# A change to a kernel

A Trainium2 kernel in raw Bass for eight cores. Each change is traced through the code before it is run; then its result is given, and at the end why.

## The inputs

The reference program's inputs, by name, type and shape, before any split over the cores:

~~~text
x: float32 [4, 256, 128]
ctx_1024: float32 [4, 512, 128]
L0_attn_wq: float32 [128, 8, 128]
L0_attn_wk: float32 [128, 8, 128]
L0_attn_wv: float32 [128, 8, 128]
L0_attn_wo: float32 [8, 128, 128]
L0_xattn_cos: float32 [512, 32]
L0_xattn_sin: float32 [512, 32]
L0_xattn_ln_lat_g: float32 [128]
L0_xattn_ln_lat_b: float32 [128]
L0_xattn_ln_ctx_g: float32 [128]
L0_xattn_ln_ctx_b: float32 [128]
L0_xattn_Wq: float32 [128, 1024]
L0_xattn_Wkv: float32 [128, 2048]
L0_xattn_Wo: float32 [1024, 128]
L0_xattn_bo: float32 [128]
L0_ffn_ln1_w: float32 [128]
L0_ffn_ln1_b: float32 [128]
L0_ffn_ln2_w: float32 [128]
L0_ffn_ln2_b: float32 [128]
L0_ffn_Wqkv: float32 [128, 384]
L0_ffn_bqkv: float32 [384]
L0_ffn_Wo: float32 [128, 128]
L0_ffn_bo: float32 [128]
L0_ffn_gate_W: float32 [128, 8]
L0_ffn_fc1_w: float32 [8, 512, 128]
L0_ffn_fc1_b: float32 [8, 512]
L0_ffn_fc2_w: float32 [8, 128, 512]
L0_ffn_fc2_b: float32 [8, 128]
~~~

## The kernel

This version passes the check below. Parts that the changes do not touch are left out, as marked.

~~~python
from collections import namedtuple
from contextlib import ExitStack
import numpy as np
import concourse.bass as bass
from concourse import mybir
F32 = mybir.dt.float32
F32R = mybir.dt.float32r
BF16 = mybir.dt.bfloat16
U32 = mybir.dt.uint32
ALU = mybir.AluOpType
ACT = mybir.ActivationFunctionType
AX = mybir.AxisListType
CORES = 8
P = 128
D = 128
B, S = 4, 256
NT = S // P
SC = 512
CT = SC // P
AH = 8
XH, XD = 16, 64
XQ = XH // 4
XS = 2 * XQ
FH, FD = 16, 8
FG = FH // 4
E, FF = 8, 512
FT = FF // P
EPS = 1e-5
MASKED = -1e30
CLIP_LO, CLIP_HI = float(np.exp(np.float32(-11.0))), float(np.exp(np.float32(11.0)))
C_ID, C_MASK, C_IOTA, C_LOW = 0, P, 3 * P, 3 * P + E
N_CONST = C_LOW + 2
V_CTX, V_LAT, V_LN1, V_LN2, V_BQ, V_BK = 0, 2, 4, 6, 8, 8 + FG
N_VEC = V_BK + FG
W1, W2, WB = 0, FF, 2 * FF
N_EXP = 2 * FF + FT
Norm = namedtuple("Norm", "raw stats eps rstd out stat mv r n")
Norm2 = namedtuple("Norm2", "sum raw stats eps rstd out first stat mv v r")
def wait(eng, sem, n):
    if n > 0:
        eng.wait_ge(sem, n)
def build_program(nc, a, out):
    with ExitStack() as ctx:
        build(nc, ctx, a, out)
def build(nc, ctx, a, out):
    def sb(name, shape, dt=F32):
        return ctx.enter_context(nc.sbuf_tensor(name, shape, dt))
    def sem(name):
        return ctx.enter_context(nc.semaphore(name))
    def sems(text):
        return [sem(n) for n in text.split()]
    PS = ctx.enter_context(nc.psum_tensor("PS", [P, 8, 512], F32))
    def bank(i):
        return PS[:, i, :]
    def mm3(pe, o, w_hi, w_lo, m_hi, m_lo, start=True, stop=True):
        pe.matmul(o, w_hi, m_hi, start=start, stop=False)
        pe.matmul(o, w_hi, m_lo, start=False, stop=False)
        return pe.matmul(o, w_lo, m_hi, start=False, stop=stop)
    def keep_clock(pe, n, o):
        for _ in range(n):
            pe.matmul(o, idle[:, 0:P], idle[:], start=True, stop=True)
# ... lines 62 to 112 left out
    OT = v_sb[:].rearrange("p t (u n) -> p (t u) n", n=S)
# ... lines 114 to 123 left out
    fmx, fden, frd = (sb(n, [P, 2, 4]) for n in ("fmx", "fden", "frd"))
    foT, frT = sb("foT", [P, 2, P]), sb("frT", [P, 2, P])
    gate_w = sb("gate_w", [P, E])
    fc2_b = sb("fc2_b", [E, D])
# ... lines 128 to 144 left out
    LATE = 16 * 8
    def norm_of(name, n):
        return Norm(*(sem(f"{name}_{s}") for s in ("raw", "stats", "eps", "rstd", "out")),
                    sb(f"{name}_stat", [P, n, 6]), sb(f"{name}_mv", [P, n, 2]),
                    sb(f"{name}_r", [P, n]), n)
    def norm2_of(name):
        return Norm2(*(sem(f"{name}_{s}") for s in ("sum", "raw", "stats", "eps", "rstd", "out", "first")),
                     sb(f"{name}_stat", [P, NT, 6]), sb(f"{name}_mv", [P, NT, 2]),
                     sb(f"{name}_v", [P, 2, NT]), sb(f"{name}_r", [P, 2, NT]))
    ln_c, ln_3, ln_o = (norm_of(*x) for x in (("lnc", CT), ("ln3", 1), ("lno", 1)))
    ln_1, ln_2 = norm2_of("ln1"), norm2_of("ln2")
    def ln_stats(dve, ln, src):
        for t in range(ln.n):
            dve.bn_stats(ln.stat[:, t, :], src[:, t, :]).then_inc(ln.raw, 1)
        for t in range(ln.n):
            dve.wait_ge(ln.raw, t + 1)
            dve.bn_aggr(ln.mv[:, t, :], ln.stat[:, t, :]).then_inc(ln.stats, 1)
        dve.wait_ge(ln.stats, ln.n)
        dve.tensor_scalar(ln.r[:], ln.mv[:, :, 1], EPS, None, ALU.add).then_inc(ln.eps, 1)
    def ln_rstd(pool, ln):
        pool.wait_ge(ln.eps, 1)
        pool.tensor_tensor(ln.r[:], ln.r[:], half[:, 0:ln.n], ALU.pow).then_inc(ln.rstd, 1)
    def ln_apply(dve, ln, src, dst):
        dve.wait_ge(ln.rstd, 1)
        for t in range(ln.n):
            dve.tensor_scalar(dst[:, t, :], src[:, t, :], ln.mv[:, t, 0:1], ln.r[:, t:t + 1],
                              ALU.subtract, ALU.mult).then_inc(ln.out, 1)
    def ln2_stats(dve, ln, src):
        for t in range(NT):
            dve.wait_ge(ln.sum, t + 1)
            dve.bn_stats(ln.stat[:, t, :], src[:, t, :]).then_inc(ln.raw, 1)
        for t in range(NT):
            dve.wait_ge(ln.raw, t + 1)
            dve.bn_aggr(ln.mv[:, t, :], ln.stat[:, t, :]).then_inc(ln.stats, 1)
        dve.wait_ge(ln.stats, NT)
        dve.tensor_scalar(ln.v[:, 0, :], ln.mv[:, :, 1], 1.0 + EPS, EPS * EPS, ALU.mult, ALU.add).then_inc(ln.eps, 1)
        dve.tensor_scalar(ln.v[:, 1, :], ln.mv[:, :, 1], EPS, None, ALU.add).then_inc(ln.eps, 1)
    def ln2_rstd(pool, ln, i):
        pool.wait_ge(ln.eps, i + 1)
        pool.tensor_tensor(ln.r[:, i, :], ln.v[:, i, :], half[:, 0:NT], ALU.pow).then_inc(ln.rstd, 1)
    def ln2_apply(dve, ln, i, src, dst, tiles, done):
        dve.wait_ge(ln.rstd, i + 1)
        for t in range(tiles):
            dve.tensor_scalar(dst[:, t, :], src[:, t, :], ln.mv[:, t, 0:1], ln.r[:, i, t:t + 1],
                              ALU.subtract, ALU.mult).then_inc(done, 1)
# ... lines 190 to 199 left out
    f_wq, f_qb, f_lb, f_T, f_act, f_QK, f_V, f_hid, f_std, f_zero, f_vsb, m2_x2b = sems(
        "f_wq f_qb f_lb f_T f_act f_QK f_V f_hid f_std f_zero f_vsb m2_x2b")
    g_S, g_max, g_exp, g_rd, g_R, g_rT, g_PT, g_pTa, g_pTv, g_O, g_oT, g_Y = sems(
        "g_S g_max g_exp g_rd g_R g_rT g_PT g_pTa g_pTv g_O g_oT g_Y")
    d_x3, d_res, d_T, d_nT, d_G, d_gl, d_top, d_ti, d_tf, d_w, d_e, d_one, d_g, d_gT, d_gTs, d_B = sems(
        "d_x3 d_res d_T d_nT d_G d_gl d_top d_ti d_tf d_w d_e d_one d_g d_gT d_gTs d_B")
    e_H, e_gelu, e_Y, e_acc = sems("e_H e_gelu e_Y e_acc")
    KV = [("key", 0, 0), ("key", 0, 1), ("key", 1, 0), ("key", 1, 1), ("value", 0, 0), ("value", 0, 1),
          ("value", 0, 2), ("key", 2, 0), ("value", 0, 3), ("key", 2, 1), ("value", 1, 0), ("value", 1, 1),
          ("key", 3, 0), ("value", 1, 2), ("key", 3, 1), ("value", 1, 3)]
    KV_BANK = [2] * 7 + [7, 0, 1, 2, 0, 7, 0, 2, 5]
    KV_MID = {3: 0, 8: 6, 9: 8}
    KV_END = {3: 1, 4: 2, 5: 3, 6: 4, 7: 5, 8: 7, 9: 9}
    KV_NORM, KV_LATE = range(10, 15), range(15, 16)
    KV_DVE = [j for j, (kind, n, _) in enumerate(KV) if kind == "key" and n >= 2]
    KV_ACT = [j for j in range(len(KV)) if j not in KV_DVE]
    XK, XV = 0, 1024
    XW_CHUNKS = [XK, XK + 512, XV, XV + 512]
    POOL_ROPE = {4: ((0, 0), (0, 1)), 5: ((0, 2),), 6: ((0, 3), (0, 4)), 7: ((0, 5), (1, 0)), 8: ((1, 1),),
                 9: ((1, 2), (1, 3))}
    POOL_XW = {1: 0, 3: 1, 5: 2, 8: 3}
    JOINED = 2
    SUM_ORDER = (0, 2, 1, 3)
    def rotated(n):
        return 2 * SUM_ORDER.index(n) + 2
    def out_bank(n):
        return (7, 2)[n % 2]
    def query_place(n, part):
        return (1 - part, 0) if n == 0 else (1, part * S)
    def kv_columns(j):
        kind, n, part = KV[j]
        return slice(XK + 256 * n + P * part, XK + 256 * n + P * part + P) if kind == "key" else \
            slice(XV + 512 * n, XV + 512 * n + 512)
    IDLE_START, IDLE_ROPE, IDLE_LN2, IDLE_T, IDLE_S, IDLE_LN3 = 5, 6, 10, 3, 6, 8
    QK_BANK = (0, 1, 2, 7)
    def factors_place(g):
        return (7, (g + 1) * P) if g < FG - 1 else (3, 0)
    def xw_step(k):
        return {3: 1, 4: 2, 6: 3}.get(k)
    with nc.Block() as block:
# ... lines 240 to 242 left out
            def aw_part(c):
                sp.dma_start(aw[:, c * 512:(c + 1) * 512], a["a_w"][c]).then_inc(in_aw[c], 16)
            def xw_part(c):
                cs = slice(c * 512, c * 512 + 512)
                sp.dma_start(xw[:, cs], a["x_w"][:, cs]).then_inc(in_xw[c], 16)
            def wvo_part(g):
                sp.dma_start(awvo[:, g], a["a_wvo"][g]).then_inc(in_wvo[g], 16)
# ... lines 250 to 280 left out
        def _(pe):
            QK, CB, SB, PT, YB, WV = 0, 2, 3, 5, 6, 7
            def drained(j):
                if j in KV_DVE:
                    pe.wait_ge(x_kprod, KV_DVE.index(j) + 1)
                else:
                    pe.wait_ge(x_kvout, KV_ACT.index(j) + 1)
# ... lines 288 to 305 left out
            def value_output_weights(g):
                pe.wait_ge(in_wvo[g], 16)
                wait(pe, a_vsb, 2 * g)
                for j in range(4):
                    last = pe.matmul(PS[:, WV, j * P:(j + 1) * P], awvo[:, g, 0, j, :], awvo[:, g, 1, j, :],
                                     start=True, stop=True)
                last.then_inc(a_W, 1)
            pe.wait_ge(p_idle, 1)
            keep_clock(pe, IDLE_START, bank(YB))
            def head_scores(u):
                pe.wait_ge(p_mask, 2)
                pe.wait_ge(a_sum, u + 1)
                wait(pe, a_prob, 2 * u - 2)
                s = PS[:, SB + u % 2, 0:3 * P]
                q, kk = rot[:, u % 2, 0, 0:S], rot[:, u % 2, 0, S:2 * S]
                pe.matmul(s, ident16[:], mask16[:, 0:3, :], start=True, stop=False, skip_group_check=True)
                pe.matmul(s[:, 0:S], q[:, 0:P], kk, start=False, stop=False, skip_group_check=True)
                pe.matmul(s[:, S:3 * P], q[:, P:S], kk[:, P:S], start=False, stop=True,
                          skip_group_check=True).then_inc(a_S, 1)
            def head_values(g, t):
                pe.wait_ge(p_xT, 2)
                pe.wait_ge(a_wvlo, g + 1)
                wait(pe, a_vsb, 2 * g + t)
                ts = slice(t * P, (t + 1) * P)
                mm3(pe, bank(WV), xT_hi[:, ts], xT_lo[:, ts], wvo_hi[:], wvo_lo[:]).then_inc(a_V, 1)
            def head_rows(u):
                pe.wait_ge(in_xT, 16)
                pe.wait_ge(in_aw[u // 2], 16)
                wait(pe, a_rot, u - 1)
                for j in range(2):
                    ws = slice(u * 256 + j * P, u * 256 + j * P + P)
                    last = pe.matmul(PS[:, QK + u % 2, j * S:(j + 1) * S], aw[:, ws], xT[:], start=True, stop=True)
                last.then_inc(a_qk, 1)
            head_rows(0)
            head_rows(1)
            keep_clock(pe, IDLE_ROPE, bank(YB))
            for k in range(1, AH + 4):
                if k == 1:
                    head_scores(0)
                    value_output_weights(0)
                u = k + 1
                if u < AH:
                    head_rows(u)
                if k == 1:
                    pe.wait_ge(ln_c.out, CT)
                    for t in range(CT):
                        last = pe.transpose(PS[:, CB, t * P:(t + 1) * P], ctx_tok[:, t, :], ident)
                    last.then_inc(c_T, 1)
                if k == 4:
                    value_output_weights(1)
                u = k - 3
                if 0 <= u < AH:
                    pe.wait_ge(a_prob, 2 * u + 2)
                    wait(pe, a_pT, u)
                    for j in range(3):
                        last = pe.transpose(PS[:, PT, j * P:(j + 1) * P],
                                            prob[:, u % 2, j * P:(j + 1) * P], ident)
                    last.then_inc(a_PT, 1)
                u = k - 4
                if 0 <= u < AH:
                    pe.wait_ge(a_pT, u + 1)
                    pe.wait_ge(a_vsb, 2 * (u // 4) + 2)
                    hs = slice(u * D, (u + 1) * D)
                    for j, (i, t) in enumerate(((0, 0), (0, 1), (1, 1))):
                        last = pe.matmul(PS[:, YB, i * D:(i + 1) * D], pT[:, u % 2, j * P:(j + 1) * P],
                                         v_sb[:, t, hs], start=(u == 0 and j == 0),
                                         stop=(u == AH - 1 and j > 0), skip_group_check=True)
                    last.then_inc(a_PV, 1)
                if k in (3, 6, 7):
                    head_values(k // 6, k % 6 % 3)
                if k in KV_MID:
                    kv_tile(KV_MID[k])
                u = k - 1
                if 1 <= u < AH:
                    head_scores(u)
                if k == 3:
                    head_values(0, 1)
                if k in KV_END:
                    kv_tile(KV_END[k])
            YB, QB, SB = 0, 1, 3
            for j in KV_NORM:
                kv_tile(j)
            drained(9)
            for t in range(NT):
                pe.wait_ge(ln_1.out, t + 1)
                last = pe.transpose(PS[:, QB, t * P:(t + 1) * P], norm[:, t, :], ident)
            last.then_inc(l_T, 1)
            for j in KV_LATE:
                kv_tile(j)
            def queries(n):
                pe.wait_ge(l_act, 1)
                pe.wait_ge(in_late, LATE)
                wait(pe, x_qT, 2 * n)
                wait(pe, x_rd, n - 2)
                for part in range(2):
                    w = (2 * n + part) * P
                    b, c = query_place(n, part)
                    if (n, part) == (0, 1):
                        drained(13)
                    pe.matmul(PS[:, b, c:c + S], xwq[:, w:w + P], lT[:],
                              start=True, stop=True, skip_group_check=True).then_inc(x_Q, 1)
            def scores(s):
                n, j = s // 2, s % 2
                pe.wait_ge(x_ksum, rotated(n))
                if s == 0:
                    pe.wait_ge(l_res, 1)
                    drained(KV_LATE[0])
                wait(pe, x_exp, 2 * s)
                for c in range(2):
                    ks = slice((2 * j + c) * P, (2 * j + c + 1) * P)
                    for part in range(2):
                        pe.wait_ge(x_qT, 2 * n + 1 + part)
                        for i in range(4):
                            r = slice(32 * i, 32 * i + 32)
                            last = pe.matmul(PS[:, SB + i, c * S:(c + 1) * S], kT[r, n, part, ks],
                                             qS[r, n % 2, part * S:(part + 1) * S], start=(part == 0),
                                             stop=(part == 1), skip_group_check=True)
                last.then_inc(x_S, 1)
            def denominators(n):
                pe.wait_ge(x_ones, 1)
                pe.wait_ge(x_qT, 2 * min(n + 2, XQ - 1) + 2)
                wait(pe, x_rd, n)
                if n < JOINED:
                    pe.wait_ge(x_s1, 2 * n + 2)
                else:
                    pe.wait_ge(x_s2, 4 * n + 2)
                for i in range(4):
                    last = pe.matmul(PS[32 * i:32 * i + 32, QB, 0:S], ones[:], xs[:, n % 2, i, :],
                                     start=True, stop=(n < JOINED), skip_group_check=True)
                if n < JOINED:
                    pass
                elif n < XQ - 1:
                    pe.wait_ge(x_s2, 4 * n + 4)
                    for i in range(4):
                        last = pe.matmul(PS[32 * i:32 * i + 32, QB, 0:S], ones[:], xs_b[:, i, :],
                                         start=False, stop=True, skip_group_check=True)
                else:
                    pe.wait_ge(x_clip, 2 * XS)
                    for c in range(2):
                        for i in range(4):
                            last = pe.matmul(PS[32 * i:32 * i + 32, QB, 0:S], ones[:], xp[:, 1, i, c, :],
                                             start=False, stop=(c == 1), skip_group_check=True)
                last.then_inc(x_D, 1)
            def values(s):
                n, j = s // 2, s % 2
                pe.wait_ge(x_clip, 2 * s + 2)
                pe.wait_ge(x_kvout, len(KV_ACT))
                pe.wait_ge(x_kprod, len(KV_DVE))
                wait(pe, x_on, 2 * n - 2)
                for c in range(2):
                    for part in range(2):
                        for i in range(4):
                            last = pe.matmul(PS[32 * i:32 * i + 32, out_bank(n), part * S:(part + 1) * S],
                                             xv[:, 2 * j + c, 4 * n + i, part, :], xp[:, s % 2, i, c, :],
                                             start=(j == 0 and c == 0 and part == 0), stop=(j == 1 and c == 1),
                                             skip_group_check=True)
                last.then_inc(x_O, 1)
            def outputs(n):
                pe.wait_ge(x_kvout, len(KV_ACT))
                for part in range(2):
                    u = 2 * n + part
                    pe.wait_ge(x_on, u + 1)
                    for t in range(NT):
                        last = pe.matmul(PS[:, YB, t * D:(t + 1) * D], OT[:, u, t * P:(t + 1) * P], x_wo[:, u, :],
                                         start=(u == 0 and t == 0), stop=(u == 2 * XQ - 1), skip_group_check=True)
                last.then_inc(x_Y, 1)
            queries(0)
            for s in range(XS + 1):
                if s < XS:
                    scores(s)
                if s == 0:
                    queries(1)
                if s in (3, 5):
                    denominators((s - 3) // 2)
                if s == XS:
                    denominators(XQ - 1)
                if s > 0:
                    values(s - 1)
                if s % 2 == 0 and s >= 4:
                    outputs(s // 2 - 2)
                if s in (2, 4):
                    queries(s // 2 + 1)
                if s == XS - 2:
                    denominators(XQ - 2)
            outputs(XQ - 1)
            TB, VB, SB, PT, OB, YB = 7, 2, 3, 0, 2, 7
            keep_clock(pe, IDLE_LN2, bank(TB))
            for t in range(NT):
                pe.wait_ge(ln_2.out, t + 1)
                last = pe.transpose(PS[:, TB, t * P:(t + 1) * P], norm[:, t, :], ident)
            last.then_inc(f_T, 1)
            keep_clock(pe, IDLE_T, bank(QK_BANK[0]))
            def group(g):
                pe.wait_ge(f_act, 1)
                pe.wait_ge(f_wq, 1)
                pe.matmul(PS[:, QK_BANK[g], 0:P], f_wqk[:, g * P:(g + 1) * P], fT[:, 0:P], start=True, stop=True)
                pe.matmul(PS[:, QK_BANK[g], P:3 * P], f_wqk[:, (FG + g) * P:(FG + g + 1) * P], fT[:],
                          start=True, stop=True).then_inc(f_QK, 1)
            def group_scores(g, p):
                pe.wait_ge(f_std, g + 1)
                wait(pe, g_exp, 4 * (g - 1) + 2 * p + 2)
                for hh in (2 * p, 2 * p + 1):
                    pe.matmul(PS[:, SB + hh, 0:S], ident16[:], mask16[:, 0:2, :], start=True, stop=False,
                              skip_group_check=True)
                for hh in (2 * p, 2 * p + 1):
                    r = slice(32 * hh, 32 * hh + 32)
                    last = pe.matmul(PS[:, SB + hh, 0:S], f_st[r, g, 0:P], f_st[r, g, P:3 * P],
                                     start=False, stop=True, skip_group_check=True)
                last.then_inc(g_S, 1)
            def group_probs(g, p):
                wait(pe, (g_pTa, g_pTv)[p], g)
                pe.wait_ge(f_std, p + 1)
                pe.wait_ge(g_exp, 4 * g + 2 * p + 2)
                for j in range(4):
                    last = pe.transpose(PS[:, PT + p, j * P:(j + 1) * P],
                                        fs[:, g % 2, 2 * p + j // 2, (j % 2) * P:(j % 2 + 1) * P], ident)
                last.then_inc(g_PT, 1)
            for g in range(FG):
                group(g)
            def group_factors(g):
                pe.wait_ge(f_std, FG)
                pe.wait_ge(g_rd, g + 1)
                for hh in range(4):
                    b, c = factors_place(g)
                    last = pe.matmul(PS[32 * hh:32 * hh + 32, b, c:c + P],
                                     frd[:, g % 2, hh:hh + 1].to_broadcast([P, 32]), ident,
                                     start=(g in (0, FG - 1)), stop=True, skip_group_check=True)
                last.then_inc(g_R, 1)
            def group_outputs(g):
                pe.wait_ge(f_vsb, 1)
                pe.wait_ge(f_std, FG)
                wait(pe, g_oT, g)
                for hh in range(4):
                    pe.wait_ge((g_pTa, g_pTv)[hh // 2], g + 1)
                    for t in range(NT):
                        last = pe.matmul(PS[32 * hh:32 * hh + 32, OB, 0:P], fv[:, t, 4 * g + hh, :],
                                         fpT[:, g % 2, 2 * hh + t, :], start=(t == 0), stop=(t == NT - 1),
                                         skip_group_check=True)
                last.then_inc(g_O, 1)
            for k in range(FG + 3):
                for p in range(2):
                    if k < FG and (k < 2 or p == 1):
                        group_scores(k, p)
                    if k == FG and p == 1:
                        group_outputs(FG - 2)
                    if 0 <= k - 1 < FG:
                        group_probs(k - 1, p)
                if k == 0:
                    keep_clock(pe, IDLE_S, bank(PT))
                if 2 <= k + 1 < FG:
                    group_scores(k + 1, 0)
                if k == 1:
                    pe.wait_ge(f_std, 3)
                    for t in range(NT):
                        last = pe.matmul(PS[:, VB, t * D:(t + 1) * D], fT[:, t * P:(t + 1) * P], f_wv[:],
                                         start=True, stop=True)
                    last.then_inc(f_V, 1)
                g = k - 3
                if 0 <= g < FG:
                    pe.wait_ge(g_oT, g + 1)
                    pe.wait_ge(g_rT, min(g + 2, FG - 1))
                    pe.matmul(PS[:, YB, 0:D], foT[:, g % 2, :], f_wo[:, g, :], start=False,
                              stop=(g == FG - 1), skip_group_check=True).then_inc(g_Y, 1)
                if 0 <= k - 1 < FG:
                    group_factors(k - 1)
                g = k - 2
                if 0 <= g < FG and k != FG:
                    group_outputs(g)
            HB, EB, GB, TB, BB = 0, (2, 3, 7), 4, 5, 6
            keep_clock(pe, IDLE_LN3, bank(TB))
            pe.wait_ge(ln_3.out, 1)
            pe.transpose(PS[:, TB, 0:P], n3[:, 0, :], ident).then_inc(d_T, 1)
            keep_clock(pe, IDLE_T, bank(HB))
            pe.wait_ge(d_nT, 1)
            pe.wait_ge(in_ex, 16 * E)
            for k in range(E + 1):
                if k < E:
                    wait(pe, e_gelu, FT * (k - 1))
                    for f in range(FT):
                        last = pe.matmul(PS[:, HB + k % 2, f * P:(f + 1) * P],
                                         experts[:, k, W1 + f * P:W1 + (f + 1) * P], nT[:], start=True, stop=True)
                    last.then_inc(e_H, 1)
                if k == 0:
                    pe.matmul(PS[:, GB, 0:E], nT[:], gate_w[:], start=True, stop=True).then_inc(d_G, 1)
                if k == 2:
                    pe.wait_ge(d_g, 3)
                    pe.transpose(PS[0:E, TB, 0:P], gates[:], ident).then_inc(d_gT, 1)
                e = k - 1
                if e >= 0:
                    if e >= 3:
                        pe.wait_ge(e_acc, e - 1)
                    for f in range(FT):
                        pe.wait_ge(e_gelu, FT * e + f + 1)
                        last = pe.matmul(PS[:, EB[e % 3], 0:D], hT[:, e % 2, f, :],
                                         experts[:, e, W2 + f * D:W2 + (f + 1) * D],
                                         start=(f == 0), stop=(f == FT - 1))
                    last.then_inc(e_Y, 1)
                if k == 2:
                    pe.wait_ge(d_gTs, 1)
                    pe.matmul(PS[:, BB, 0:D], gT[:], fc2_b[:], start=True, stop=True).then_inc(d_B, 1)
        @block.scalar
        def _(act):
            act.wait_ge(p_half, 1)
            act.activation(warm[:], half[:], ACT.Exp).then_inc(p_warm, 1)
            act.dma_start(vec[:], a["vec"]).then_inc(in_vec, 16)
            def high_xw(c):
                cs = slice(XW_CHUNKS[c], XW_CHUNKS[c] + 512)
                act.wait_ge(in_xw[XW_CHUNKS[c] // 512], 16)
                act.copy(xw_hi[:, cs], xw[:, cs]).then_inc(x_whi, 1)
            act.wait_ge(in_const, 16)
            act.copy(ident16[:], ident).then_inc(p_mask, 1)
            for j in (0, 2):
                last = act.copy(mask16[:, j:j + 2, :].rearrange("p a b -> p (a b)"),
                                const[:, C_MASK:C_MASK + 2 * P])
            last.then_inc(p_mask, 1)
            def kv_out(j):
                kind, n, st = KV[j]
                if j in KV_DVE:
                    return
                act.wait_ge(x_kv, j + 1)
                if kind == "key":
                    act.copy(kT[:, n, st, :], bank(KV_BANK[j])).then_inc(x_kvout, 1)
                else:
                    act.copy(xv[:, st, 8 * n:8 * n + 8, :, :],
                             bank(KV_BANK[j]).rearrange("p (h a d) -> p h a d", h=8, a=2)).then_inc(x_kvout, 1)
            CB, SB, PT, WV = 2, 3, 5, 7
            def high_wvo(g):
                act.wait_ge(a_W, g + 1)
                act.copy(wvo_hi[:], bank(WV)).then_inc(a_wvhi, 1)
            def value_copy(g, t):
                act.wait_ge(a_V, 2 * g + t + 1)
                act.copy(v_sb[:, t, g * 512:(g + 1) * 512], bank(WV)).then_inc(a_vsb, 1)
            high_xw(0)
            act.wait_ge(c_off, 1)
            for t in range(CT):
                act.activation(ctx_tok[:, t, :], ctx_tok[:, t, :], ACT.Identity, bias=c_shift[:, t:t + 1],
                               scale=ln_c.r[:, t:t + 1]).then_inc(ln_c.out, 1)
            for k in range(2, AH + 3):
                u = k - 2
                if 0 <= u < AH:
                    act.wait_ge(a_max, u + 1)
                    for i in range(2):
                        cols = slice(S * i, S + P * i)
                        act.activation(PS[:, SB + u % 2, cols], PS[:, SB + u % 2, cols], ACT.Exp,
                                       bias=nmax[:, u % 2, i:i + 1], accum_out=den[:, u % 2, i:i + 1])\
                           .then_inc(a_exp, 1)
                u = k - 3
                if 0 <= u < AH:
                    act.wait_ge(a_PT, u + 1)
                    wait(act, a_PV, u - 1)
                    act.copy(pT[:, u % 2, :], PS[:, PT, 0:3 * P]).then_inc(a_pT, 1)
                if k == 4:
                    high_wvo(1)
                if k in (3, 6, 7):
                    value_copy(k // 6, k % 6 % 3)
                if k == 2:
                    high_wvo(0)
                    act.wait_ge(c_T, 1)
                    act.wait_ge(in_vec, 16)
                    act.activation(cT[:], bank(CB), ACT.Identity, bias=vec[:, V_CTX + 1:V_CTX + 2],
                                   scale=vec[:, V_CTX:V_CTX + 1]).then_inc(c_act, 1)
                    act.wait_ge(c_act, 1)
                    act.copy(cT_hi[:], cT[:]).then_inc(c_hi, 1)
                if k in KV_MID:
                    kv_out(KV_MID[k])
                if k == 3:
                    value_copy(0, 1)
                if k in KV_END:
                    kv_out(KV_END[k])
                if xw_step(k) is not None:
                    high_xw(xw_step(k))
            QB, SB = 1, 3
            for j in KV_NORM:
                kv_out(j)
            def queries_copy(n, parts):
                act.wait_ge(x_Q, 2 * n + parts.stop)
                wait(act, x_S, 2 * n - 2)
                w = (parts.stop - parts.start) * S
                b, c = query_place(n, parts.start)
                act.copy(qS[:, n % 2, parts.start * S:parts.stop * S], PS[:, b, c:c + w])\
                    .then_inc(x_qT, parts.stop - parts.start)
            act.wait_ge(l_T, 1)
            act.activation(lT[:], PS[:, QB, 0:S], ACT.Identity, bias=vec[:, V_LAT + 1:V_LAT + 2],
                           scale=vec[:, V_LAT:V_LAT + 1]).then_inc(l_act, 1)
            for j in KV_LATE:
                kv_out(j)
            queries_copy(0, slice(0, 1))
            queries_copy(0, slice(1, 2))
            for s in range(XS):
                for m in range(2):
                    act.wait_ge(x_S, s + 1)
                    wait(act, x_O, s - 1)
                    if s >= 2:
                        act.wait_ge(x_s2, 2 * (s - 2) + m + 1)
                    act.activation(xp[:, s % 2, 2 * m:2 * m + 2, :, :].rearrange("p i c n -> p (i c n)"),
                                   PS[:, SB + 2 * m:SB + 2 * m + 2, :].rearrange("p a n -> p (a n)"),
                                   ACT.Exp, scale=XD ** -0.5).then_inc(x_exp, 1)
                if s == 0:
                    queries_copy(1, slice(0, 2))
                if s in (2, 4):
                    queries_copy(s // 2 + 1, slice(0, 2))
            TB, SB, PT, OB = 7, 3, 0, 2
            act.wait_ge(f_T, 1)
            act.activation(fT[:], PS[:, TB, 0:S], ACT.Identity, bias=vec[:, V_LN1 + 1:V_LN1 + 2],
                           scale=vec[:, V_LN1:V_LN1 + 1]).then_inc(f_act, 1)
            def high(g):
                act.wait_ge(f_lb, 2)
                act.wait_ge(f_QK, g + 1)
                for j, cols in enumerate((slice(0, P), slice(P, 3 * P))):
                    act.activation(f_hi[:, g, cols], PS[:, QK_BANK[g], cols], ACT.Identity,
                                   bias=low_bias[:, j, g:g + 1], scale=const[:, C_LOW + j:C_LOW + j + 1])\
                       .then_inc(f_hid, 1)
            for g in range(FG - 1):
                high(g)
            for k in range(FG + 1):
                for p in range(2):
                    if k < FG:
                        for hh in (2 * p, 2 * p + 1):
                            act.wait_ge(g_max, 2 * k + p + 1)
                            wait(act, g_PT, 2 * (k - 1))
                            wait(act, g_rd, k - 1)
                            act.activation(fs[:, k % 2, hh, :], PS[:, SB + hh, 0:S], ACT.Exp,
                                           bias=fmx[:, k % 2, hh:hh + 1], accum_out=fden[:, k % 2, hh:hh + 1])\
                               .then_inc(g_exp, 1)
                    g = k - 1
                    if p == 0 and 0 <= g < FG:
                        act.wait_ge(g_PT, 2 * g + 1)
                        wait(act, g_O, g - 1)
                        act.copy(fpT[:, g % 2, 0:4, :].rearrange("p a b -> p (a b)"), bank(PT)).then_inc(g_pTa, 1)
                if k == 0:
                    high(FG - 1)
                g = k - 1
                if 0 <= g < FG:
                    b, c = factors_place(g)
                    act.wait_ge(g_R, g + 1)
                    wait(act, g_oT, g - 1)
                    act.copy(frT[:, g % 2, :], PS[:, b, c:c + P]).then_inc(g_rT, 1)
            act.activation(warm[:], half[:], ACT.Gelu).then_inc(p_warm, 1)
            HB, TB = 0, 5
            act.wait_ge(d_T, 1)
            act.activation(nT[:], PS[:, TB, 0:P], ACT.Identity, bias=vec[:, V_LN2 + 1:V_LN2 + 2],
                           scale=vec[:, V_LN2:V_LN2 + 1]).then_inc(d_nT, 1)
            for e in range(E):
                wait(act, e_Y, e - 1)
                act.wait_ge(e_H, e + 1)
                for f in range(FT):
                    act.activation(hT[:, e % 2, f, :], PS[:, HB + e % 2, f * P:(f + 1) * P], ACT.Gelu,
                                   bias=experts[:, e, WB + f:WB + f + 1]).then_inc(e_gelu, 1)
                if e == 1:
                    act.wait_ge(d_gT, 1)
                    act.copy(gT[:], PS[0:E, TB, 0:P]).then_inc(d_gTs, 1)
        @block.vector
        def _(dve):
            dve.wait_ge(in_xT, 16)
            dve.tensor_copy(xT_hi[:], xT[:]).then_inc(p_xT, 1)
            dve.wait_ge(p_xT, 1)
            dve.tensor_tensor(xT_lo[:], xT[:], xT_hi[:].bitcast(F32), ALU.subtract).then_inc(p_xT, 1)
            QK, SB, YB, WV = 0, 3, 6, 7
            def key_products(n, part):
                j = KV.index(("key", n, part))
                dve.wait_ge(x_kv, j + 1)
                dve.wait_ge(in_cs, 32)
                raw = bank(KV_BANK[j])
                dve.tensor_tensor(kT[:, n, part, :], raw, x_cos[:], ALU.mult)
                wait(dve, x_ksum, rotated(2) - 1 + part if n > 2 else 0)
                dve.tensor_tensor(k_t2[:, part, :], raw, x_sin[:], ALU.mult).then_inc(x_kprod, 1)
            for k in range(AH + 3):
                u = k - 2
                if 0 <= u < AH:
                    dve.wait_ge(a_S, u + 1)
                    s = bank(SB + u % 2)
                    dve.tensor_reduce(nmax[:, u % 2, 0:1], s[:, 0:S], AX.X, ALU.max, negate=True)
                    dve.tensor_reduce(nmax[:, u % 2, 1:2], s[:, S:3 * P], AX.X, ALU.max, negate=True)\
                       .then_inc(a_max, 1)
                if k == 3:
                    dve.wait_ge(c_hi, 1)
                    dve.tensor_tensor(cT_lo[:], cT[:], cT_hi[:].bitcast(F32), ALU.subtract).then_inc(c_lo, 1)
                u = k
                if u < AH:
                    dve.wait_ge(a_qk, u + 1)
                    dve.wait_ge(in_rope, 16)
                    wait(dve, a_S, u - 1)
                    raw = bank(QK + u % 2)
                    both = "p (w n) -> p w n"
                    dve.tensor_tensor(rot[:, u % 2, 0, :].rearrange(both, w=2), raw.rearrange(both, w=2),
                                      a_rope[:, 0, :].unsqueeze(1).to_broadcast([P, 2, S]), ALU.mult)
                    for r in range(2):
                        to, fr = slice(64 * r, 64 * r + 64), slice(64 - 64 * r, 128 - 64 * r)
                        last = dve.tensor_tensor(rot[to, u % 2, 1, :].rearrange(both, w=2),
                                                 raw[fr, :].rearrange(both, w=2),
                                                 a_rope[fr, 1, :].unsqueeze(1).to_broadcast([64, 2, S]), ALU.mult)
                    last.then_inc(a_rot, 1)
                if k == 0:
                    dve.wait_ge(in_ctx, 16)
                    ln_stats(dve, ln_c, ctx_tok)
                    dve.tensor_scalar(c_mean[:], ln_c.mv[:, :, 0], -1.0, None, ALU.mult).then_inc(c_neg, 1)
                if k == AH + 1:
                    key_products(2, 0)
                u = k - 2
                if 0 <= u < AH:
                    dve.wait_ge(a_exp, 2 * u + 2)
                    dve.reciprocal(rden[:, u % 2, :], den[:, u % 2, :]).then_inc(a_rden, 1)
                    dve.wait_ge(a_rden, u + 1)
                    wait(dve, a_PT, u - 1)
                    for i in range(2):
                        cols = slice(S * i, S + P * i)
                        dve.tensor_scalar(prob[:, u % 2, cols], PS[:, SB + u % 2, cols], rden[:, u % 2, i:i + 1],
                                          None, ALU.mult).then_inc(a_prob, 1)
                if k in (2, 4):
                    dve.wait_ge(a_wvhi, k // 4 + 1)
                    dve.tensor_tensor(wvo_lo[:], bank(WV), wvo_hi[:].bitcast(F32), ALU.subtract).then_inc(a_wvlo, 1)
                if k == AH + 2:
                    key_products(2, 1)
            dve.wait_ge(a_PV, AH)
            dve.wait_ge(in_xtok, 16)
            total = PS[:, YB, 0:NT * D].rearrange("p (t d) -> p t d", t=NT)
            for t in range(NT):
                dve.tensor_tensor(total[:, t, :], total[:, t, :], x_tok[:, t, :], ALU.add).then_inc(ln_1.sum, 1)
            ln2_stats(dve, ln_1, total)
            ln2_apply(dve, ln_1, 0, total, norm, NT, ln_1.out)
            dve.tensor_copy(resid[:], total).then_inc(l_res, 1)
            YB, QB = 0, 1
            for part in range(2):
                key_products(3, part)
            def clip(s, m):
                dve.wait_ge(x_exp, 2 * s + m + 1)
                p = xp[:, s % 2, 2 * m:2 * m + 2, :, :].rearrange("p i c n -> p (i c n)")
                dve.tensor_scalar(p, p, CLIP_LO, CLIP_HI, ALU.max, ALU.min).then_inc(x_clip, 1)
            def normalise(n, pieces):
                dve.wait_ge(x_D, n + 1)
                dve.reciprocal(xrd[:], PS[:, QB, 0:S]).then_inc(x_rd, 1)
                dve.wait_ge(x_rd, n + 1)
                dve.wait_ge(x_O, 2 * n + 2)
                w = 2 // pieces
                for part in range(0, 2, w):
                    dve.tensor_tensor(OT[:, 2 * n + part:2 * n + part + w, :],
                                      PS[:, out_bank(n), part * S:(part + w) * S]
                                      .rearrange("p (w n) -> p w n", w=w),
                                      xrd[:].unsqueeze(1).to_broadcast([P, w, S]), ALU.mult).then_inc(x_on, w)
            for s in range(XS):
                if s % 2 == 1 and s >= 3:
                    normalise((s - 3) // 2, 1)
                for m in range(2):
                    clip(s, m)
                if s == XS - 4:
                    ln2_apply(dve, ln_1, 1, resid, x1, NT, ln_1.first)
            normalise(XQ - 1, 2)
            dve.wait_ge(x_Y, XQ)
            dve.wait_ge(m_x1b, 1)
            for t in range(NT):
                dve.tensor_tensor(resid[:, t, :], PS[:, YB, t * D:(t + 1) * D], x1[:, t, :], ALU.add)\
                   .then_inc(ln_2.sum, 1)
            ln2_stats(dve, ln_2, resid)
            ln2_apply(dve, ln_2, 0, resid, norm, NT, ln_2.out)
            ln2_apply(dve, ln_2, 1, resid, x2, 1, ln_2.first)
            SB, PT, VB, OB, YB = 3, 0, 2, 2, 7
            def stack(g):
                dve.wait_ge(f_qb, 2)
                dve.wait_ge(f_hid, 2 * g + 2)
                for j, cols in enumerate((slice(0, P), slice(P, 3 * P))):
                    last = dve.scalar_tensor_tensor(f_st[:, g, cols], PS[:, QK_BANK[g], cols],
                                                    qk_bias[:, j, g:g + 1], f_hi[:, g, cols].bitcast(F32),
                                                    ALU.add, ALU.subtract)
                last.then_inc(f_std, 1)
            def group_max(g, p):
                hs = slice(2 * p, 2 * p + 2)
                dve.wait_ge(g_S, 2 * g + p + 1)
                dve.tensor_reduce(fmx[:, g % 2, hs], PS[:, SB + 2 * p:SB + 2 * p + 2, 0:S], AX.X, ALU.max,
                                  negate=True).then_inc(g_max, 1)
            def group_factors(g):
                dve.wait_ge(g_exp, 4 * g + 4)
                wait(dve, g_R, g - 1)
                dve.reciprocal(frd[:, g % 2, :], fden[:, g % 2, :]).then_inc(g_rd, 1)
            def group_scale(g):
                dve.wait_ge(g_O, g + 1)
                dve.wait_ge(g_rT, g + 1)
                wait(dve, g_Y, g - 1)
                dve.tensor_tensor(foT[:, g % 2, :], PS[:, OB, 0:P], frT[:, g % 2, :], ALU.mult).then_inc(g_oT, 1)
            def group_copy(g):
                dve.wait_ge(g_PT, 2 * g + 2)
                wait(dve, g_O, g - 1)
                dve.tensor_copy(fpT[:, g % 2, 4:8, :].rearrange("p a b -> p (a b)"), bank(PT + 1)).then_inc(g_pTv, 1)
            def values():
                dve.wait_ge(f_V, 1)
                dve.wait_ge(f_zero, 1)
                dve.tensor_tensor(fv[:, :, :, 0:FD],
                                  PS[:, VB, 0:S].rearrange("p (t h d) -> p t h d", t=NT, d=FD),
                                  rows[:, 2, :].rearrange("p (h d) -> p h d", d=FD).unsqueeze(1)
                                  .to_broadcast([P, NT, FH, FD]), ALU.add).then_inc(f_vsb, 1)
            stack(0)
            stack(1)
            for k in range(FG + 2):
                if k < FG:
                    group_max(k, 0)
                if 0 <= k - 1 < FG:
                    group_factors(k - 1)
                if k < FG:
                    group_max(k, 1)
                if k in (0, 1):
                    stack(k + 2)
                if k == 1:
                    values()
                if k == FG:
                    group_scale(k - 2)
                if 0 <= k - 1 < FG:
                    group_copy(k - 1)
                if 0 <= k - 2 < FG and k != FG:
                    group_scale(k - 2)
            dve.wait_ge(g_Y, FG)
            dve.wait_ge(m2_x2b, 1)
            dve.tensor_tensor(x3[:, 0, :], PS[:, YB, 0:D], resid[:, 0, :], ALU.add).then_inc(d_x3, 1)
            dve.wait_ge(d_x3, 1)
            ln_stats(dve, ln_3, x3)
            ln_apply(dve, ln_3, x3, n3)
            GB, BB, EB = 4, 6, (2, 3, 7)
            dve.wait_ge(d_G, 1)
            dve.tensor_copy(gl[:], PS[:, GB, 0:E]).then_inc(d_gl, 1)
            dve.wait_ge(d_gl, 1)
            dve.max(out=top[:], in_=gl[:]).then_inc(d_top, 1)
            dve.wait_ge(d_top, 1)
            dve.tensor_tensor(gw[:, 0:1], top[:, 1:2], top[:, 0:1], ALU.subtract).then_inc(d_w, 1)
            dve.max_index(out=topi[:], in_max=top[:], in_values=gl[:]).then_inc(d_ti, 1)
            dve.wait_ge(d_ti, 1)
            dve.tensor_copy(topf[:], topi[:, 0:2]).then_inc(d_tf, 1)
            dve.wait_ge(d_e, 1)
            dve.tensor_scalar(gw[:, 3:4], gw[:, 1:2], 1.0, None, ALU.add).then_inc(d_w, 1)
            dve.wait_ge(d_w, 2)
            dve.reciprocal(gw[:, 2:3], gw[:, 3:4]).then_inc(d_w, 1)
            dve.wait_ge(d_w, 3)
            dve.tensor_tensor(gw[:, 3:4], gw[:, 1:2], gw[:, 2:3], ALU.mult).then_inc(d_w, 1)
            dve.wait_ge(d_w, 4)
            dve.wait_ge(d_tf, 1)
            for i, g in enumerate((g1, g2)):
                dve.tensor_scalar(g[:], const[:, C_IOTA:C_IOTA + E], topf[:, i:i + 1], gw[:, 2 + i:3 + i],
                                  ALU.is_equal, ALU.mult).then_inc(d_g, 1)
            dve.wait_ge(d_g, 2)
            dve.tensor_tensor(gates[:], g1[:], g2[:], ALU.add).then_inc(d_g, 1)
# ... lines 943 to 954 left out
        def _(pool):
# ... lines 956 to 969 left out
            def key_sums(n, which, term):
                if which == 0:
                    pool.tensor_tensor(kT[:, n, 1, :], kT[:, n, 1, :], term[:, 0, :], ALU.add).then_inc(x_ksum, 1)
                else:
                    pool.tensor_tensor(kT[:, n, 0, :], kT[:, n, 0, :], term[:, 1, :], ALU.subtract)\
                        .then_inc(x_ksum, 1)
# ... lines 976 to 1007 left out
            for s in range(XS - 1):
# ... lines 1009 to 1011 left out
                for m in range(2):
# ... lines 1013 to 1016 left out
                    pool.tensor_tensor(to, xp[:, s % 2, hs, 0, :], xp[:, s % 2, hs, 1, :], ALU.add).then_inc(x_s2, 1)
                if j == 1 and n < JOINED:
                    for m in range(2):
                        hs = slice(2 * m, 2 * m + 2)
# ... lines 1021 to 1063 left out
def kernel(**x):
# ... lines 1065 to 1067 left out
    def tiles(v):
        return v.reshape(-1, P, v.shape[-1]).transpose(1, 0, 2)
    wqk = np.concatenate([x["L0_attn_wq"], x["L0_attn_wk"]], 2).reshape(D, 4, 512).transpose(1, 0, 2)
    wkv = x["L0_xattn_Wkv"]
    def halves(w):
        return w.reshape(D, XQ, 4, 2, XD // 2).transpose(0, 1, 3, 2, 4).reshape(D, XH * XD)
# ... lines 1074 to 1083 left out
    shared = {
        "x_cos": np.tile(x["L0_xattn_cos"].T, (4, 1)),
        "x_sin": np.tile(x["L0_xattn_sin"].T, (4, 1)),
# ... lines 1087 to 1106 left out
    for core in range(CORES):
# ... lines 1108 to 1119 left out
    a = {k: nc.dram_tensor("in_" + k, v.shape, mybir.dt.from_np(v.dtype), kind="ExternalInput").ap()
         for k, v in maps[0].items()}
    out = nc.dram_tensor("out_dram", (P, D), F32, kind="ExternalOutput").ap()
# ... lines 1123 to 1127 left out
~~~

## The check

Each version is built for the chip and then run in the instruction-level simulator with its race detector on. The run must end, and the outputs must be finite and agree with the reference within bounds. A version can fail by a data race, a semaphore race, a deadlock, NaN or inf, wrong values, a read of memory that it has not written, or a refusal by the build. The simulator fills memory that was never written with NaN and refuses most reads of bytes that still belong to an earlier tile. The race detector takes semaphore waits and drains, with what follows from them, as order. Queue order serves between TensorE's matmuls and transposes, except in the row-tile case below; on another engine it does not order a compute instruction's write after an earlier compute instruction's read, whatever the distance. It also counts as data races, when nothing orders them, two engines on one PSUM bank and 32-partition quadrant, reads included; two matmuls from different row tiles of one tiling mode into one bank and quadrant; and two Pool instructions in which different Q7 cores both read or both write the same 16 partitions, the cores being counted from each operand's start partition. A wait on an engine's compute instruction covers its earlier compute instructions. Most reads of SBUF or PSUM bytes last written under another tensor's name are refused, padding included.

## Change 1, to the kernel above

~~~diff
--- before.py
+++ after.py
@@ -525,6 +525,8 @@
             def group_factors(g):
                 pe.wait_ge(f_std, FG)
                 pe.wait_ge(g_rd, g + 1)
+                if g < FG - 1:
+                    wait(pe, g_rT, g)
                 for hh in range(4):
                     b, c = factors_place(g)
                     last = pe.matmul(PS[32 * hh:32 * hh + 32, b, c:c + P],
@@ -715,6 +717,11 @@
                     act.activation(f_hi[:, g, cols], PS[:, QK_BANK[g], cols], ACT.Identity,
                                    bias=low_bias[:, j, g:g + 1], scale=const[:, C_LOW + j:C_LOW + j + 1])\
                        .then_inc(f_hid, 1)
+            def factors_copy(g):
+                b, c = factors_place(g)
+                act.wait_ge(g_R, g + 1)
+                wait(act, g_oT, g - 1)
+                act.copy(frT[:, g % 2, :], PS[:, b, c:c + P]).then_inc(g_rT, 1)
             for g in range(FG - 1):
                 high(g)
             for k in range(FG + 1):
@@ -727,6 +734,8 @@
                             act.activation(fs[:, k % 2, hh, :], PS[:, SB + hh, 0:S], ACT.Exp,
                                            bias=fmx[:, k % 2, hh:hh + 1], accum_out=fden[:, k % 2, hh:hh + 1])\
                                .then_inc(g_exp, 1)
+                    if p == 0 and 0 <= k - 2 < FG - 1:
+                        factors_copy(k - 2)
                     g = k - 1
                     if p == 0 and 0 <= g < FG:
                         act.wait_ge(g_PT, 2 * g + 1)
@@ -734,12 +743,8 @@
                         act.copy(fpT[:, g % 2, 0:4, :].rearrange("p a b -> p (a b)"), bank(PT)).then_inc(g_pTa, 1)
                 if k == 0:
                     high(FG - 1)
-                g = k - 1
-                if 0 <= g < FG:
-                    b, c = factors_place(g)
-                    act.wait_ge(g_R, g + 1)
-                    wait(act, g_oT, g - 1)
-                    act.copy(frT[:, g % 2, :], PS[:, b, c:c + P]).then_inc(g_rT, 1)
+                if k == FG:
+                    factors_copy(FG - 1)
             act.activation(warm[:], half[:], ACT.Gelu).then_inc(p_warm, 1)
             HB, TB = 0, 5
             act.wait_ge(d_T, 1)
~~~

### Trace

1. The diff, hunk by hunk.
 - PE `group_factors(g)`: for g < 3 adds `wait(pe, g_rT, g)`. Touches semaphore `g_rT`, ahead of the writes to bank 7.
 - ACT: new helper `factors_copy(g)`. It waits for `g_R` and `g_oT`, reads PSUM at `factors_place(g)`, writes `frT[:, g % 2]` and increments `g_rT`.
 - ACT loop: at p == 0, k = 2, 3, 4, calls `factors_copy(0)`, `(1)`, `(2)` between the Exp pair and the `fpT` copy.
 - ACT loop: removes the old copy at the end of k = 1 to 4. Adds `factors_copy(3)` at k == 4 after the p loop.

2. Places and shapes. FG = 4. `factors_place` gives (7, 128), (7, 256), (7, 384) and (3, 0). The copy is [128, 128] F32 from PSUM to SBUF on ScalarE, the same operands as before. All names used by the helper exist: `frT` is declared, and `wait` and `factors_place` are in scope. `g_rT` still gets four increments in the order g = 0 to 3, all from ACT, so each count names one copy.

3. PE order by hand.
 - k=0: S(0,0), S(0,1), idle matmuls.
 - k=1: S(1,0), T(0,0), S(1,1), T(0,1), S(2,0), f_V, F(0).
 - k=2: T(1,0), S(2,1), T(1,1), S(3,0), F(1), O(0).
 - k=3: T(2,0), S(3,1), T(2,1), Y(0), F(2), O(1).
 - k=4: T(3,0), O(2), T(3,1), Y(1), F(3).
 - k=5: Y(2), O(3).
 - k=6: Y(3).

4. Does the new wait close a cycle in the first trip that has it? F(1) waits `g_rd` >= 2 and `g_rT` >= 1. `factors_copy(0)` stands in ACT k=2 after Exp(2, hh 0 and 1). Those need `g_max` >= 5, `g_PT` >= 2 and `g_rd` >= 1. `g_max` = 5 follows S(2,0), issued in PE k=1 and itself needing `g_exp` >= 6, which ACT k=1 p=0 supplies. `g_PT` = 2 is from PE k=1, and `g_rd` = 1 from DVE k=1. `g_R` >= 1 is F(0), also PE k=1. Everything lies before F(1), so the wait is met.

5. Middle trip, k=3. Y(0) waits `g_oT` >= 1 and `g_rT` >= `min(2, 3)` = 2. `g_rT` = 2 is `factors_copy(1)` in ACT k=3, behind Exp(3, hh 0 and 1), which need `g_max` >= 7, `g_PT` >= 4 and `g_rd` >= 2. `g_max` = 7 is DVE `group_max(3, 0)`, which in DVE order stands behind `group_scale(0)`. That needs `g_O` >= 1 (O(0), PE k=2) and `g_rT` >= 1. Both come before Y(0). S(3,0) is PE k=2.
 ACT reaches k=3 through Exp(2, hh 2 and 3), needing `g_max` >= 6 from S(2,1), PE k=2. `factors_copy(1)` needs `g_R` >= 2, which is F(1), PE k=2. Y(0) therefore proceeds. F(2) then waits `g_rT` >= 2, already passed by Y(0), and `g_rd` >= 3, from `g_exp` >= 12 and `g_R` >= 1. All are available.

6. Between those, T(2,0) needs `g_pTa` >= 2, and that copy now sits behind `factors_copy(0)` in ACT k=2. Its needs are `g_R` >= 1 and `g_PT` >= 3, the latter T(1,0) in PE k=2. No part of that depends on T(2,0).

7. Last trips. T(3,0) needs `g_pTa` >= 3: ACT k=3, behind `factors_copy(1)`, with `g_PT` >= 5 and `g_O` >= 1, both issued by then. `g_exp` >= 14 is also from ACT k=3. O(2) needs `g_oT` >= 2: `group_scale(1)` waits `g_O` >= 2 (O(1), PE k=3) and `g_rT` >= 2. It stands behind `group_max(3, 1)` and `group_copy(2)`, which need S(3,1), T(2,1) and `g_O` >= 1.
 T(3,1) needs `g_exp` >= 16, from ACT k=3 p=1, with `g_max` = 8. Y(1) waits `g_rT` >= 3: `factors_copy(2)`, ACT k=4, needs `g_R` >= 3 (F(2), PE k=3) and `g_oT` >= 1. F(3) needs `g_rd` = 4, from `g_exp` = 16 and `g_R` >= 2.
 ACT then copies `fpT` for g=3 (`g_PT` >= 7, `g_O` >= 2) and runs `factors_copy(3)` with `g_R` >= 4 and `g_oT` >= 2. `group_scale(2)` needs `g_O` = 3, `g_rT` = 3 and `g_Y` = 1, so Y(2) proceeds. O(3) needs `g_oT` = 3 and both transposed-copy counts at 4. `group_scale(3)` needs `g_rT` = 4 and `g_Y` = 2. Y(3) ends the chain, with no cycle.

8. Does a later copy let ACT read bank 7 while PE writes it? The PSUM page of the Trainium skill calls any two engines on one bank and quadrant a collision, even at disjoint columns. The next bank 7 writers after F(0) are F(1), Y(0), F(2), Y(1), Y(2), Y(3).
 - copy(0) starts after F(0) completes; the next writer F(1) waits `g_rT` >= 1. Formerly F(1) had no such wait, so the added line is needed here and covers it.
 - copy(1) starts after F(1); the next writer Y(0) waits for 2.
 - copy(2) starts after `g_R` = 3, hence after Y(0), since matmuls complete in program order; the next writer Y(1) waits for 3.
 - Y(2) and Y(3) come later with all bank 7 copies done.

9. Does F(0) collide with earlier bank 7 users? QK_BANK[3] is 7, read by `high(3)` and `stack(3)`. `pe.wait_ge(f_std, FG)` follows `f_hid` >= 8, so both readers are finished.

10. F(3) has no new wait. It writes bank 3, read by Exp(3, 0) and the maxima; `g_rd` >= 4 implies `g_exp` >= 16, which closes those. copy(3) reads bank 3 after `g_R` = 4. The next bank 3 writer is expert e=1, beyond `g_rT` = 4, `g_oT` = 4, `g_Y` = 4, `d_x3` and `d_nT`.

11. SBUF slots. copy(2) overwrites `frT` slot 0, read by `group_scale(0)`; `wait(act, g_oT, g - 1)` gives 1. copy(3) overwrites slot 1 and waits for 2, which covers `group_scale(1)`. Each `group_scale(g)` waits `g_rT` >= g+1 before reading. `frd` reuse is held by `wait(dve, g_R, g - 1)`, untouched.

12. The old block made ACT wait for `g_R` before the next Exp trip. Did something lean on that? Exp(2) rewrites `fs` slot 0, read by T(0,*): `g_PT` >= 2 closes it. Exp(3) has `g_PT` >= 4. `fden` reuse has `g_rd` >= k-1. `fpT` reuse has `g_O` >= g-1, present in both copies. Bank 0 is held by `g_pTa`. The score banks are held by `g_exp`. Each hazard has its own wait.

13. Accumulation bits. F(0) with `start=True` clears bank 7's bits; F(1), F(2) and Y(0) find clear columns and overwrite, and Y(1) to Y(3) add. PE order is unchanged, so values stay the same.

14. Weighing. No fault was found. The riskiest new access is `factors_copy(0)` reading bank 7 in ACT k=2 while PE approaches F(1); `wait(pe, g_rT, g)` in `group_factors` closes it, and `pe.wait_ge(g_rT, min(g + 2, FG - 1))` closes the later ones. The omitted lines of this section do not bear on these waits. The forecast is that the version passes.

Verdict before the run: it passes the check (chance of passing: 95 in 100).

### Result

The version passed the check. It also gave the right result on a Trainium2 chip.

## Why change 1 passed

A near version failed with a data race:

~~~text
PsumBankConflict: PSUM bank conflict (core 0): PE WRITE(PS) and the earlier Activation READ(PS) both use PSUM bank 7, partitions 0-31, and nothing orders them: the earlier instruction is Activation instruction #100 and engine PE is only synchronized with Activation instructions through #99.
Prior Instruction I-1420 : ACT TensorCopy wait:S[g_R]>=1 out=[dt.float32@frT_set:[[256, 128], [1, 128]]] in=[dt.float32@PS_set+3712:[[4096, 128], [1, 128]]]  update:S[g_rT]++1
[cut]
~~~

From that version to this one:

~~~diff
--- before.py
+++ after.py
@@ -526,4 +526,6 @@
                 pe.wait_ge(f_std, FG)
                 pe.wait_ge(g_rd, g + 1)
+                if g < FG - 1:
+                    wait(pe, g_rT, g)
                 for hh in range(4):
                     b, c = factors_place(g)
~~~

The easiest place to break was bank 7. The change moves `factors_copy(0)` behind the first two Exp activations of ACT k=2. In the kernel before it, the copy ended ACT k=1. PE issued `group_scores(3, 0)` before `group_factors(1)`, and its `wait(pe, g_exp, 4 * (g - 1) + 2 * p + 2)` asks for 10, the second Exp of k=2. By the check's rule that wait covered the earlier copy.

After the move the copy comes just after that tenth Exp, so `g_exp` no longer covers it. `g_rd` >= 2 needs only `g_exp` >= 8. The added `wait(pe, g_rT, g)` asks `g_rT` >= 1 before `group_factors(1)` writes bank 7.

The near version lacks exactly those two lines. Its message names the ACT copy with `S[g_R]>=1` at `PS_set+3712`, which is 7 * 512 + 128, the place of g=0. PE was synchronized through #99, likely the tenth Exp, and the copy is #100. The PE write is not printed; likely it is the first matmul of `group_factors(1)`, at partitions 0-31. The rule, from the check, the message and the PSUM page, is that two engines on one bank and quadrant need an order, even at disjoint columns.

The trace in hindsight. The forecast was right. Step 8 decided it: "the next writer F(1) waits `g_rT` >= 1", and the near run confirms the conflict without that line. Step 8 did not name what had protected F(1) before, the `g_exp` >= 10 wait of `group_scores(3, 0)`. The recounts hold: the PE order of step 3; `g_max` 5 and 7; `g_rT` 1, 2 and 3 for F(1), Y(0) and Y(1); `g_exp` 14 and 16; `f_hid` 8. The pass settles the deadlock doubts of steps 4 to 7 and the reuse doubts of steps 8 to 12 for the simulator. Step 14 sets the omitted lines aside. The change touches none of them, but the chains of steps 4 to 7 also pass waits on `f_qb`, `f_lb` and `f_zero`, whose increments are not printed; the pass shows that these are met.

To carry over. When a PSUM read is moved later on its engine, recount each wait by which the bank's next writer was ordered after it: a count reached by an instruction now in front of the read no longer covers it, even if the columns are disjoint.
